# A change to a kernel

A Trainium2 kernel in raw Bass. Each change is traced through the code before it is run; then its result is given, and at the end why.

## The inputs

From the reference program:

~~~python
kernel_name = 'mk_vit_tower_cls_d1_tok_img256_r4_f965d7'
~~~

The reference program's inputs, by name, type and shape:

~~~text
x: float32 [32, 64, 64, 3]
cls_tok: float32 [1, 1, 64]
L0_tok_fc0_w: float32 [3, 32]
L0_tok_fc0_b: float32 [32]
L0_tok_sw0: float32 [32, 32, 20, 20]
L0_tok_cw0: float32 [32, 32]
L0_tok_cb0: float32 [32]
L0_tok_sw1: float32 [32, 32, 20, 20]
L0_tok_cw1: float32 [32, 32]
L0_tok_cb1: float32 [32]
L0_tok_sw2: float32 [32, 32, 20, 20]
L0_tok_cw2: float32 [32, 32]
L0_tok_cb2: float32 [32]
L0_tok_sw3: float32 [32, 32, 20, 20]
L0_tok_cw3: float32 [32, 32]
L0_tok_cb3: float32 [32]
L0_tok_fc1_w: float32 [32, 64]
L0_tok_fc1_b: float32 [64]
L0_tok_fc2_w: float32 [64, 1]
L0_tok_fc2_b: float32 [1]
L0_attn_w_qkv: float32 [64, 192]
L0_attn_b_qkv: float32 [192]
L0_attn_w_proj: float32 [64, 64]
L0_attn_b_proj: float32 [64]
L0_ffn_gate_w: float32 [64, 64]
L0_ffn_lattice_weights: float32 [64, 64, 64]
L0_ffn_out_w: float32 [64, 64]
L0_ffn_out_b: float32 [64]
L0_ffn_ln_g: float32 [64]
L0_ffn_ln_b: float32 [64]
~~~

## The kernel

This version passes the check below. Parts that the changes do not touch are left out, as marked.

~~~python
from contextlib import ExitStack
import concourse.bass as bass
from concourse import mybir
NIMG, GRID, CH, MODES, LAYERS = 32, 64, 32, 20, 4
FC = 64
RI = 2
B4 = 4
NG = 4
GIMG = B4 * NG
PASSES = NIMG // GIMG
H2 = 2
HH = GRID // H2
PIX = GRID * GRID
BANK = 512
KYG = MODES // B4
KXD = MODES // B4
MIXB = KYG * KXD
KOUT = RI * MODES
N_XT = PIX // BANK
N_TR = MODES // B4
SPK = 3
N_F = -(-KYG // SPK)
N_MIX = (MIXB + 3) // 4
N_G = MODES // B4
N_X = PIX // BANK
AHEAD = 4
SLOTS = 3
PARTS = [(0, 3), (3, KYG)]
FB = 4
TOK = GRID + 1
HEADS, HD = 8, 8
EXPERTS, TOPK = 64, 6
RADIUS = 32
EPS = 1e-5
NT = NIMG * TOK
BC = 4
NC = NIMG // BC
CT = BC * TOK
NZ = 5
ZT = NT // NZ
VH = HD + 1
LW = EXPERTS + 2
SENTINEL = -3.0e38
LB = 8
LK = NIMG // LB
ZR = 6
LN_STEP = 13
LAG = 3
TAIL_LOADS = 13
CONST_LOADS = 11
F32, BF16 = mybir.dt.float32, mybir.dt.bfloat16
ALU = mybir.AluOpType
ACT = mybir.ActivationFunctionType
AX = mybir.AxisListType
class Count:
    def __init__(self, sem, per_turn, unit=1, credit=0):
        self.sem, self.stride, self.unit, self.credit = sem, per_turn * unit, unit, credit
class Halves:
    def __init__(self, v, a, per_turn, credit=0):
        self.counts = [Count(v, per_turn // 2, credit=credit), Count(a, per_turn // 2, credit=credit)]
    def sem(self, n):
        return self.counts[n % 2].sem
class Turns:
    def __init__(self, eng, name, counts):
        self.eng, self.strides = eng, sorted({c.stride for c in counts})
        self.base = {n: eng.alloc_register(f"{name}_{n}") for n in self.strides}
        self.value = eng.alloc_register(f"{name}_value")
        self.second = eng.alloc_register(f"{name}_second")
        for r in self.base.values():
            eng.reg_mov(r, 0)
    def wait(self, count, done):
        self.eng.reg_add(self.value, self.base[count.stride], done * count.unit + count.credit)
        self.eng.wait_ge(count.sem, self.value)
    def wait_both(self, count, done, other, other_done):
        self.eng.reg_add(self.value, self.base[count.stride], done * count.unit + count.credit)
        self.eng.reg_add(self.second, self.base[other.stride], other_done * other.unit + other.credit)
        self.eng.wait_ge(count.sem, self.value)
        self.eng.wait_ge(other.sem, self.second)
    def wait_job(self, halves, n):
        self.wait(halves.counts[n % 2], n // 2 + 1)
    def wait_jobs(self, halves, n):
        self.wait_both(halves.counts[0], (n + 1) // 2, halves.counts[1], n // 2)
    def next(self):
        for n in self.strides:
            self.eng.reg_add(self.base[n], self.base[n], n)
def forward_steps(first):
    steps = []
    banks, step, lead = (0, N_TR, 0) if first else (NG * N_XT, N_XT, N_XT)
    for k in range(NG * step + lead + 3):
# ... lines 90 to 93 left out
        for stage, delay in (("turn", lead and 1), ("rows", lead and 3 or 2)):
            n, j = divmod(k - lead - delay, step)
            if 0 <= n < NG and j < N_TR:
                steps.append((stage, (n, j)))
    return steps
def inverse_steps():
    steps = [("pointwise", u) for u in range(AHEAD)] + [("modes", (0, j)) for j in range(N_G)]
    for u in range(NG * N_X + 1):
# ... lines 102 to 108 left out
        if AHEAD <= u + 2 < NG * N_X:
            steps.append(("pointwise", u + 2))
    return steps
FIRST_FORWARD, FORWARD, INVERSE = forward_steps(True), forward_steps(False), inverse_steps()
def vit_kernel(nc, xall, fc0_all, fc0_t, spec_w, conv_wb, fc1_w, fc1_b, fc2_w, fc2_b,
# ... lines 114 to 117 left out
    with ctx:
        def sb(name, shape, dt=F32):
            return ctx.enter_context(nc.sbuf_tensor(name, shape, dt))
        def sem(name):
            return ctx.enter_context(nc.semaphore(name))
        X = sb("X", [128, NG, PIX])
        XT = sb("XT", [128, 2, BANK])
        T1 = sb("T1", [128, 2, KOUT, GRID])
        T1C = sb("T1C", [128, KOUT, GRID])
        TR = sb("TR", [128, 2, B4, MODES, CH])
        SPEC = sb("SPEC", [128, KYG, MODES, RI * GIMG])
        SW = sb("SW", [128, SLOTS, B4, MODES * CH])
        MIXED = sb("MIXED", [128, MIXB * 128])
        spec_mem = SPEC[:].rearrange("p a b c -> p (a b c)")
        MODE = spec_mem[:, 0:MODES * B4 * CH].rearrange("p (y n) -> p y n", y=MODES)
        G = T1[:].rearrange("p s a b -> p s (a b)").rearrange("p s (h k) -> p s h k", k=MODES)
        GT = TR[:, 0].rearrange("p a b c -> p (a b c)")[0:H2 * KOUT, 0:4 * 4 * 128].rearrange("p (s h n) -> p s h n", s=4, h=4)
        DW = sb("DW", [128, H2 * KOUT])
        DH = sb("DH", [128, KOUT])
        EH = sb("EH", [128, GRID * RI])
        EW = sb("EW", [H2 * KOUT, H2 * GRID])
        ident = sb("ident", [128, 128])
        CWALL = sb("CWALL", [128, LAYERS, 129])
        CW = sb("CW", [128, 129])
# ... lines 142 to 147 left out
        WQKV, WP = sb("WQKV", [GRID, 3 * GRID]), sb("WP", [GRID, GRID])
        BQK, BV, BP = sb("BQK", [GRID, 2]), sb("BV", [TOK, GRID]), sb("BP", [TOK, GRID])
        GATE, WO, OB = sb("GATE", [GRID, EXPERTS]), sb("WO", [128, GRID]), sb("OB", [TOK, GRID])
        LNG, LNB = sb("LNG", [TOK, GRID]), sb("LNB", [TOK, GRID])
        HM = sb("HM", [GRID, HEADS])
        OUTSIDE = sb("OUTSIDE", [TOK, TOK])
        BAND4 = sb("BAND4", [TOK, 4 * TOK])
        XALL = X[:, NG - 1, :]
        FH = TR[:].rearrange("p r a b c -> p (r a b c)")[:, 0:2 * FB * BANK].rearrange("p (r n) -> p r n", n=BANK)
        HO = T1[:, 0].rearrange("p a b -> p (a b)")[:, 0:4 * BANK].rearrange("p (a b) -> p a b", a=4)
        PSALL = ctx.enter_context(nc.psum_tensor("PSALL", [128, 8, BANK], F32))
        PS = [PSALL[:, i, :] for i in range(8)]
# ... lines 160 to 164 left out
        NP = NG * N_X
        NF = 2 * NP
# ... lines 167 to 176 left out
        piece_in = [Count(sem(f"weights_piece_loaded{i}"), len(range(i, KYG, SLOTS)), unit=64) for i in range(SLOTS)]
        stored = [Count(sem(f"spectrum_stored{i}"), 1, unit=16 * (b - a), credit=1) for i, (a, b) in enumerate(PARTS)]
        loaded_first = [Count(sem(f"first_modes_loaded{i}"), 1, unit=64) for i in range(len(PARTS))]
        loaded = [None] + [Count(sem(f"modes_loaded{g}"), 1, unit=64) for g in range(1, NG)]
        cw_set = Count(sem("layer_weights_set"), 1)
# ... lines 182 to 189 left out
        COLUMN_COUNTS = [xt_full, t1_full, t1_ready] + xt_ready.counts
        LAYER_COUNTS = [tr_full, sp_full, sp_ready, mix_full, mix_ready, piece_used, g_full, g_ready, gt_full, gt_ready,
                        x_full, x_ready, cw_set] + tr_ready.counts + stored + loaded_first + loaded[1:] + piece_in
        PASS_COUNTS = [w0c_full, w0c_ready, co_in, fc1_full, fc1_ready, fc2_full, fc2_ready, ho_out, pass_done, w0_in]
        arena = X[:].rearrange("p g n -> p (g n)")
        H = arena[0:TOK, 0:2048].rearrange("p (b d) -> p b d", b=NIMG)
        Y = arena[0:TOK, 2048:6144].rearrange("p (b t d) -> p b t d", b=NIMG, t=2)
        TMP = arena[0:TOK, 6144:8192].rearrange("p (b d) -> p b d", b=NIMG)
        YT = arena[:, 8192:8192 + NT]
        QT = arena[0:GRID, 10272:10272 + NT]
        KT = arena[0:GRID, 12352:12352 + NT]
        V = T1[0:TOK, 0].rearrange("p a b -> p (a b)")[:, 0:NIMG * HEADS * VH].rearrange("p (b h e) -> p b h e", b=NIMG, h=HEADS)
        O = T1[0:TOK, 1].rearrange("p a b -> p (a b)")[:, 0:2048].rearrange("p (b d) -> p b d", b=NIMG)
        modes_mem = TR[:].rearrange("p r a b c -> p (r a b c)")
        KM = modes_mem[0:GRID, 0:2 * HEADS * CT].rearrange("p (r h t) -> p r h t", r=2, h=HEADS)
        sw_mem = SW[:].rearrange("p a b c -> p (a b c)")
        HT = HEADS * TOK
        PR = sw_mem[0:TOK, 0:4 * HT].rearrange("p (r h t) -> p r h t", r=4, h=HEADS)
        PT = sw_mem[0:TOK, 4 * HT:6 * HT].rearrange("p (r h t) -> p r h t", r=2, h=HEADS)
        NV = TMP
        OT = MIXED[0:GRID, 0:2 * CT].rearrange("p (r t) -> p r t", r=2)
        LG = arena[0:TOK, 12352:12352 + NIMG * LW].rearrange("p (b e) -> p b e", b=NIMG)
        LR = MIXED[0:TOK, 0:NIMG * LW].rearrange("p (b e) -> p b e", b=NIMG)
        SC = arena[0:TOK, 10272:10272 + NIMG * EXPERTS].rearrange("p (b e) -> p b e", b=NIMG)
        SC2 = T1[0:TOK].rearrange("p s a b -> p (s a b)")[:, 0:2 * NIMG * EXPERTS].rearrange("p (b t e) -> p b t e", b=NIMG, t=2)
        ZX = modes_mem[:, NT:NT + ZR * ZT].rearrange("p (r t) -> p r t", r=ZR)
        LT = modes_mem[:, 0:NT]
        SHM = sw_mem[:, 2048:2048 + NT // 2].bitcast(BF16)
        SLO = sw_mem[0:EXPERTS, 2048 + NT // 2:2048 + NT].bitcast(BF16)
        REST = sw_mem[:, 2048 + NT:2048 + NT + 2 * CT].rearrange("p (r t) -> p r t", r=2)
        WE = spec_mem[:, 0:EXPERTS // 2 * GRID].rearrange("p (e d) -> p e d", d=GRID)
        SEL = sw_mem[:, 0:2048].bitcast(BF16).rearrange("p (e n) -> p e n", n=128)
        SQ = T1[0:TOK].rearrange("p s a b -> p (s a b)")[:, 0:NIMG * GRID].rearrange("p (b d) -> p b d", b=NIMG)
        M8 = spec_mem[0:TOK, MODES * B4 * CH:MODES * B4 * CH + NIMG * 8].rearrange("p (b e) -> p b e", b=NIMG)
        smx = sb("smx", [TOK, NIMG, HEADS])
        emx = sb("emx", [TOK, NIMG, HEADS])
        rden = sb("rden", [TOK, NIMG, HEADS])
        st = sb("st", [TOK, 4, NIMG])
        h_in, tail_w = sem("tokens_loaded"), sem("tail_weights_loaded")
        we_in, sel_ready = sem("expert_weights_loaded"), sem("selector_ready")
        nv_full, nv_ready, em_ready, nw_ready = sem("outside_full"), sem("outside_ready"), sem("exp_max_ready"), sem("outside_weighed")
        ones_set = sem("ones_set")
        high_ready, rest_ready, mid_ready, lo_ready = sem("high_ready"), sem("rest_ready"), sem("middle_ready"), sem("low_ready")
        dve_step = sem("dve_step")
        var_ready, dev_ready = sem("variance_ready"), sem("deviation_ready")
        centred, squared, y_ready = sem("centred"), sem("squared"), sem("layernorm_ready")
        hb_ready, hl_ready, ob_ready = sem("residual_and_bias_ready"), sem("residual_and_shift_ready"), sem("output_bias_ready")
        chosen, weighed, ln_ready, scaled = sem("chosen"), sem("chosen_weighed"), sem("last_layernorm_ready"), sem("last_scaled")
        yt_full, yt_ready = sem("yt_full"), sem("yt_ready")
        q_full, q_ready = sem("q_full"), sem("q_ready")
        k_full, k_ready = sem("k_full"), sem("k_ready")
        v_full, v_ready = sem("v_full"), sem("v_ready")
        km_ready, s_full, s_ready = sem("masked_keys_ready"), sem("scores_full"), sem("scores_ready")
        max_ready, sub_ready, exp_ready = sem("max_ready"), sem("shifted_ready"), sem("exp_ready")
        pt_full, pt_ready = sem("pt_full"), sem("pt_ready")
        o_full, o_ready = sem("o_full"), sem("o_ready")
# ... lines 246 to 254 left out
        SPR = [PSALL[:, 2 * i:2 * i + 2, 0:4 * TOK] for i in range(2)]
        PTP = PSALL[:, 4:6, 0:4 * TOK]
        def tail_sync(sp):
            sp.dma_start(H[0:1], cls_rows).then_inc(h_in, 16)
            sp.dma_start(H[1:TOK], hid_scr.rearrange("p g r b (h w) -> h (p g r b) w", w=GRID)).then_inc(h_in, 16)
            sp.dma_start(WE, w_expert).then_inc(we_in, 16)
            for k in range(LK):
                a = slice(k * LB, (k + 1) * LB)
                sp.wait_ge(out_ready, k + 1)
                sp.dma_start(out.rearrange("b t d -> t b d")[:, a], TMP[:, a]).then_inc(out_stored, 16)
            sp.wait_ge(out_stored, 16 * LK)
        def tail_tensor(pe):
            pe.wait_ge(tail_w, 16 * TAIL_LOADS)
            def transposes(c, ready, src, width, dst, full):
                for i in range(BC):
                    m = pe.transpose(dst[0:width, i * TOK:(i + 1) * TOK], src(c * BC + i), ident[0:TOK, 0:TOK])
                m.then_inc(full, 1)
            def qkv(c):
                pe.wait_ge(yt_ready, c + 1)
                x = YT[0:GRID, c * CT:(c + 1) * CT]
                if c:
                    pe.wait_ge(q_ready, c)
                pe.matmul(PS[2][0:GRID, 0:CT], WQKV[:, 0:GRID], x, start=True, stop=True).then_inc(q_full, 1)
                if c:
                    pe.wait_ge(k_ready, c)
                pe.matmul(PS[3][0:GRID, 0:CT], WQKV[:, GRID:2 * GRID], x, start=True, stop=True).then_inc(k_full, 1)
                if c:
                    pe.wait_ge(v_ready, c)
# ... lines 283 to 287 left out
            def outside_sums(c):
                pe.wait_ge(v_ready, c + 1)
                if c >= 2:
                    pe.wait_ge(nv_ready, c - 1)
                pe.matmul(PS[5 + c % 2][0:TOK, 0:BC * GRID].rearrange("p (b h e) -> p b h e", b=BC, h=HEADS), OUTSIDE[:],
                          V[:, c * BC:(c + 1) * BC, :, 0:HD], start=True, stop=True).then_inc(nv_full, 1)
            for c in range(NC + 2):
                if c < NC:
                    pe.wait_ge(y_ready, c * BC // LB + 1)
                    if c >= 2:
                        pe.wait_ge(yt_ready, c - 1)
# ... lines 299 to 320 left out
            def turn_probs(b):
                pe.wait_ge(exp_ready, b + 1)
                if b:
                    pe.wait_ge(pt_ready, b)
                for h in range(HEADS):
                    m = pe.transpose(PTP[0:TOK, h // 4, h % 4 * TOK:(h % 4 + 1) * TOK], PR[:, b % 4, h, :],
                                     ident[0:TOK, 0:TOK])
                m.then_inc(pt_full, 1)
            def values(b):
                pe.wait_ge(pt_ready, b + 1)
                if b % BC == 0 and b:
                    pe.wait_ge(o_ready, b // BC)
                for h in range(HEADS):
                    m = pe.matmul(PS[6][0:TOK, (b % BC * HEADS + h) * VH:(b % BC * HEADS + h + 1) * VH], PT[:, b % 2, h, :],
                                  V[:, b, h, :], start=True, stop=True)
                m.then_inc(o_full, 1)
            def turn_attended(c):
                pe.wait_ge(o_ready, c + 1)
                if c:
                    pe.wait_ge(pj_ready, c)
                transposes(c, None, lambda b: O[:, b, :], GRID, PS[7], ot_full)
            def project(c):
                pe.wait_ge(ot_ready, c + 1)
                for i in range(BC):
                    m = pe.matmul(PS[7][0:TOK, i * GRID:(i + 1) * GRID], OT[:, c % 2, i * TOK:(i + 1) * TOK], WP[:],
                                  start=True, stop=True)
                m.then_inc(pj_full, 1)
# ... lines 348 to 358 left out
            for c in range(NC + 1):
                if c < NC:
                    pe.wait_ge(y_ready, LK + c * BC // LB + 1)
                    if c >= 2:
                        pe.wait_ge(yt_ready, NC + c - 1)
                    transposes(c, None, lambda b: Y[:, b].rearrange("p t d -> p (t d)"), 128, PS[c % 2], yt_full)
                if c:
                    pe.wait_ge(yt_ready, NC + c)
                    if c >= 3:
                        pe.wait_ge(lg_ready, c - 2)
                    for i in range(BC):
                        b = (c - 1) * BC + i
                        m = pe.matmul(PS[2 + (c - 1) % 2][0:TOK, i * EXPERTS:(i + 1) * EXPERTS],
                                      YT[0:GRID, b * TOK:(b + 1) * TOK], GATE[:], start=True, stop=True)
                    m.then_inc(lg_full, 1)
            pe.wait_ge(yt_ready, 2 * NC)
            for c in range(NC):
                pe.wait_ge(sc_ready, c + 1)
                if c >= 2:
                    pe.wait_ge(rest_ready, c - 1)
                transposes(c, None, lambda b: SC2[:, b].rearrange("p t e -> p (t e)"), 2 * EXPERTS, PS[c % 2], st_full)
            pe.wait_ge(rest_ready, NC)
            pe.wait_ge(lg_ready, NC)
            pe.wait_ge(we_in, 16)
            pe.wait_ge(sel_ready, 2)
            PAIRS = EXPERTS // 2
            def broadcast(n):
                z, ep = n // PAIRS, n % PAIRS
                if ep == 0:
                    chunks = -(-(z + 1) * ZT // CT)
                    pe.wait_ge(mid_ready, chunks)
                    pe.wait_ge(lo_ready, chunks)
                if n >= 4:
                    pe.wait_ge(zx_ready, n - 3)
                pe.matmul(PS[n % 4][:, 0:ZT], SEL[:, ep, :], SHM[:, z * ZT:(z + 1) * ZT], start=True, stop=False)
                pe.matmul(PS[n % 4][:, 0:ZT], SEL[0:EXPERTS, ep, :], SLO[:, z * ZT:(z + 1) * ZT],
                          start=False, stop=True).then_inc(bc_full, 1)
            def expert_products(n):
                z, ep = n // PAIRS, n % PAIRS
                pe.wait_ge(zx_ready, n + 2)
                if ep == 0 and z >= 2:
                    pe.wait_ge(lt_ready, z - 1)
                for i in range(2):
                    m = pe.matmul(PS[4 + z % 2][64 * i:64 * i + GRID, 0:ZT], WE[:, ep + i, :], ZX[:, (n + i) % ZR, :],
                                  start=(ep == 0), stop=(ep == PAIRS - 2), tile_position=(0, 64 * i), skip_group_check=True)
                m.then_inc(zx_used, 1)
# ... lines 405 to 410 left out
            for c in range(NC):
                pe.wait_ge(lt_ready, -(-(c + 1) * CT // ZT))
                if c >= 2:
                    pe.wait_ge(f_ready, c - 1)
# ... lines 415 to 419 left out
        def tail_scalar(act):
            act.wait_ge(tail_w, 16 * TAIL_LOADS)
            def feature_rows(c, rows, done):
                act.wait_ge(yt_full, done + c + 1)
                nc.scalar.copy(YT[0:rows, c * CT:(c + 1) * CT], PS[c % 2][0:rows, 0:CT]).then_inc(yt_ready, 1)
            def deviation(n, k):
                a = slice(k * LB, (k + 1) * LB)
                act.wait_ge(var_ready, n * LK + k + 1)
                nc.scalar.activation(st[:, 2, a], st[:, 1, a], ACT.Sqrt).then_inc(dev_ready, 1)
            deviation(0, 0)
            deviation(0, 1)
            feature_rows(0, GRID, 0)
            for k in range(2, LK):
                deviation(0, k)
            for c in range(NC):
                if c + 1 < NC:
                    feature_rows(c + 1, GRID, 0)
                act.wait_ge(q_full, c + 1)
                nc.scalar.activation(QT[:, c * CT:(c + 1) * CT], PS[2][0:GRID, 0:CT], ACT.Identity, bias=BQK[:, 0:1]
                                     ).then_inc(q_ready, 1)
                act.wait_ge(k_full, c + 1)
                nc.scalar.activation(KT[:, c * CT:(c + 1) * CT], PS[3][0:GRID, 0:CT], ACT.Identity, bias=BQK[:, 1:2]
                                     ).then_inc(k_ready, 1)
                if c:
# ... lines 444 to 446 left out
            def mask_keys(c, heads):
                for h in heads:
                    nc.scalar.activation(KM[:, c % 2, h, :], KT[:, c * CT:(c + 1) * CT], ACT.Copy,
                                         scale=HM[:, h:h + 1]).then_inc(km_ready, 1)
            mask_keys(0, range(HEADS))
            for i in range(LN_STEP + (LK - 1) * LB + 3):
                if i < NIMG - BC:
                    c, r = i // BC, i % BC
# ... lines 455 to 457 left out
                if 1 <= i <= NIMG:
                    b = i - 1
                    act.wait_ge(sub_ready, b + 1)
                    nc.scalar.activation(PR[:, b % 4], PR[:, b % 4], ACT.Exp).then_inc(exp_ready, 1)
                    if b % BC == BC - 1:
                        a = slice(b - BC + 1, b + 1)
                        nc.scalar.activation(emx[:, a], smx[:, a], ACT.Exp, scale=-1.0).then_inc(em_ready, 1)
                if i >= LAG and i - LAG < NIMG:
                    b = i - LAG
                    act.wait_ge(pt_full, b + 1)
                    if b >= 2:
                        act.wait_ge(o_full, b - 1)
                    nc.scalar.copy(PT[:, b % 2].rearrange("p (a h) t -> p a (h t)", a=2), PTP[0:TOK]).then_inc(pt_ready, 1)
                if i > LAG + 1 and (i - LAG - 2) % BC == BC - 1:
                    turn_out(act, (i - LAG - 2) // BC)
                if i >= LN_STEP + 2 and (i - LN_STEP - 2) % LB == 0:
                    deviation(1, (i - LN_STEP - 2) // LB)
            def exp_logits(k):
                a = slice(k * LB, (k + 1) * LB)
                act.wait_ge(le_ready, k + 1)
                nc.scalar.activation(SC[:, a], SC[:, a], ACT.Exp).then_inc(lx_ready, 1)
            for c in range(NC + 1):
                if c < NC:
                    feature_rows(c, 128, NC)
                if c:
                    a = slice((c - 1) * BC, c * BC)
                    act.wait_ge(lg_full, c)
                    nc.scalar.copy(LG[:, a, 0:EXPERTS],
                                   PS[2 + (c - 1) % 2][0:TOK, 0:BC * EXPERTS].rearrange("p (b e) -> p b e", b=BC)
                                   ).then_inc(lg_ready, 1)
                if c >= 4 and c % 2 == 0:
                    exp_logits(c // 2 - 2)
            act.wait_ge(y_ready, 2 * LK)
            nc.scalar.copy(*selector(1)).then_inc(sel_ready, 1)
            exp_logits(LK - 1)
            for c in range(NC):
                act.wait_ge(st_full, c + 1)
                nc.scalar.copy(SHM[:, c * CT:(c + 1) * CT], PS[c % 2][:, 0:CT]).then_inc(high_ready, 1)
            for z in range(NZ):
                act.wait_ge(zx_used, (z + 1) * (EXPERTS // 4))
                nc.scalar.copy(LT[:, z * ZT:(z + 1) * ZT], PS[4 + z % 2][:, 0:ZT]).then_inc(lt_ready, 1)
            for k in range(LK):
                deviation(2, k)
        def selector(half):
            r = slice(64 * half, 64 * half + EXPERTS)
            return (SEL[r].rearrange("p a n -> p (a n)").rearrange("p (e n) -> p e n", e=EXPERTS),
                    ident[r, r].unsqueeze(2).broadcast_to([EXPERTS, EXPERTS, GRID]))
        def outside_sums_out(act, c):
            act.wait_ge(nv_full, c + 1)
            nc.scalar.copy(NV[:, c * BC:(c + 1) * BC, :], PS[5 + c % 2][0:TOK, 0:BC * GRID].rearrange("p (b d) -> p b d", b=BC)
                           ).then_inc(nv_ready, 1)
        def turn_out(act, c):
            act.wait_ge(ot_full, c + 1)
            nc.scalar.copy(OT[:, c % 2, :], PS[7][0:GRID, 0:CT]).then_inc(ot_ready, 1)
        def tail_pool(pool):
            pool.wait_ge(tail_w, 16 * TAIL_LOADS)
            def square(n, k):
                a = slice(k * LB, (k + 1) * LB)
                pool.wait_ge(centred, n * LK + k + 1)
                nc.gpsimd.tensor_tensor(Y[:, a, 1, :] if n < 2 else SQ[:, a], TMP[:, a], TMP[:, a], ALU.mult).then_inc(squared, 1)
            for k in range(LK):
                square(0, k)
            nc.gpsimd.tensor_tensor(H, H, BP[:].unsqueeze(1).broadcast_to([TOK, NIMG, GRID]), ALU.add).then_inc(hb_ready, 1)
            def weigh_outside(c):
                a = slice(c * BC, (c + 1) * BC)
                pool.wait_ge(em_ready, c + 1)
                nc.gpsimd.tensor_tensor(NV[:, a].rearrange("p b (h e) -> p (b h) e", h=HEADS),
                                        NV[:, a].rearrange("p b (h e) -> p (b h) e", h=HEADS),
                                        emx[:, a].rearrange("p b h -> p (b h)").unsqueeze(2).broadcast_to([TOK, BC * HEADS, HD]),
                                        ALU.mult).then_inc(nw_ready, 1)
            pool.wait_ge(nv_ready, NC)
            for i in range(LN_STEP + (LK - 1) * LB + 2):
                if i < NIMG:
                    pool.wait_ge(max_ready, i + 1)
                    nc.gpsimd.tensor_tensor(PR[:, i % 4], PR[:, i % 4],
                                            smx[:, i, :].unsqueeze(2).broadcast_to([TOK, HEADS, TOK]),
                                            ALU.subtract).then_inc(sub_ready, 1)
                if BC <= i <= NIMG and i % BC == min(1, NIMG - i):
                    weigh_outside(i // BC - 1)
                if i > LN_STEP and (i - LN_STEP - 1) % LB == 0:
                    square(1, (i - LN_STEP - 1) // LB)
            pool.wait_ge(y_ready, 2 * LK)
            nc.gpsimd.tensor_copy(*selector(0)).then_inc(sel_ready, 1)
            for k in range(LK):
                a = slice(k * LB, (k + 1) * LB)
                pool.wait_ge(chosen, k + 1)
                pool.wait_ge(lx_ready, k + 1)
                nc.gpsimd.tensor_tensor(SC[:, a], SC[:, a], TMP[:, a], ALU.mult).then_inc(weighed, 1)
            for c in range(NC):
                t = slice(c * CT, (c + 1) * CT)
                pool.wait_ge(rest_ready, c + 1)
                nc.gpsimd.tensor_copy(SLO[:, t], REST[0:EXPERTS, c % 2]).then_inc(lo_copied, 1)
                pool.wait_ge(lo_copied, c + 1)
                nc.gpsimd.tensor_tensor(SLO[:, t], REST[0:EXPERTS, c % 2], SLO[:, t], ALU.subtract).then_inc(lo_ready, 1)
            whole = [TOK, NIMG, GRID]
            nc.gpsimd.tensor_tensor(H, H, LNB[:].unsqueeze(1).broadcast_to(whole), ALU.add).then_inc(hl_ready, 1)
            nc.gpsimd.tensor_tensor(SC, Y[:, :, 0, :], OB[:].unsqueeze(1).broadcast_to(whole), ALU.add).then_inc(ob_ready, 1)
            pool.wait_ge(hl_ready, 1)
            for k in range(LK + 1):
                if k < LK:
                    square(2, k)
                if k:
                    a = slice((k - 1) * LB, k * LB)
                    pool.wait_ge(ln_ready, k)
                    nc.gpsimd.tensor_tensor(TMP[:, a], TMP[:, a], LNG[:].unsqueeze(1).broadcast_to([TOK, LB, GRID]), ALU.mult
                                            ).then_inc(scaled, 1)
                    pool.wait_ge(scaled, k)
                    nc.gpsimd.tensor_tensor(TMP[:, a], TMP[:, a], H[:, a], ALU.add).then_inc(out_ready, 1)
        def tail_vector(dve):
            steps = [0]
            def link(ins):
                steps[0] += 1
                ins.then_inc(dve_step, 1)
                dve.wait_ge(dve_step, steps[0])
            def over(x, n=LB):
                return x.unsqueeze(2).broadcast_to([TOK, n, GRID])
            def rows(x, n):
                return x.unsqueeze(1).broadcast_to([TOK, n, GRID])
            def centre(src, k):
                a = slice(k * LB, (k + 1) * LB)
                link(nc.vector.reduce_sum(st[:, 0, a], src[:, a], AX.X))
                link(nc.vector.tensor_scalar(st[:, 0, a], st[:, 0, a], 1.0 / GRID, None, ALU.mult))
                nc.vector.tensor_tensor(TMP[:, a], src[:, a], over(st[:, 0, a]), ALU.subtract).then_inc(centred, 1)
            def deviations(squares, n, k):
                a = slice(k * LB, (k + 1) * LB)
                dve.wait_ge(squared, n * LK + k + 1)
                link(nc.vector.reduce_sum(st[:, 1, a], squares[:, a], AX.X))
                nc.vector.tensor_scalar(st[:, 1, a], st[:, 1, a], 1.0 / GRID, EPS, ALU.mult, ALU.add).then_inc(var_ready, 1)
                dve.wait_ge(dev_ready, n * LK + k + 1)
                link(nc.vector.reciprocal(st[:, 3, a], st[:, 2, a]))
                return a
            dve.wait_ge(tail_w, 16 * TAIL_LOADS)
            dve.wait_ge(h_in, 32)
            for k in range(LK + 1):
                if k < LK:
                    centre(H, k)
                if k:
                    a = deviations(Y[:, :, 1, :], 0, k - 1)
                    nc.vector.tensor_tensor(Y[:, a, 0, :], TMP[:, a], over(st[:, 3, a]), ALU.mult).then_inc(y_ready, 1)
            nc.vector.memset(V[:, :, :, HD:VH], 1.0).then_inc(ones_set, 1)
            for c in range(NC):
# ... lines 599 to 603 left out
            def attended(c):
                a = slice(c * BC, (c + 1) * BC)
                heads = lambda x: x.rearrange("p b (h e) -> p (b h) e", h=HEADS)
                sums = PS[6][0:TOK, 0:BC * HEADS * VH].rearrange("p (n e) -> p n e", e=VH)
                inverse = rden[:, a, :].rearrange("p b h -> p (b h)")
                dve.wait_ge(o_full, (c + 1) * BC)
                nc.vector.reciprocal(inverse.unsqueeze(2), sums[:, :, HD:VH])
                dve.wait_ge(nw_ready, c + 1)
                link(nc.vector.tensor_tensor(heads(O[:, a, :]), sums[:, :, 0:HD], heads(NV[:, a, :]), ALU.subtract))
                nc.vector.tensor_tensor(heads(O[:, a, :]), heads(O[:, a, :]),
                                        inverse.unsqueeze(2).broadcast_to([TOK, BC * HEADS, HD]), ALU.mult).then_inc(o_ready, 1)
            def residual(c):
                a = slice(c * BC, (c + 1) * BC)
                dve.wait_ge(pj_full, c + 1)
                if c == 0:
                    dve.wait_ge(hb_ready, 1)
                nc.vector.tensor_tensor(H[:, a, :], PS[7][0:TOK, 0:BC * GRID].rearrange("p (b d) -> p b d", b=BC),
                                        H[:, a, :], ALU.add).then_inc(pj_ready, 1)
            for i in range(LN_STEP + (LK - 1) * LB + 3):
                if i < NIMG:
                    dve.wait_ge(s_full, i + 1)
                    if i >= 4:
                        dve.wait_ge(pt_full, i - 3)
                    nc.vector.tensor_tensor(
                        PR[:, i % 4].rearrange("p (a h) t -> p a (h t)", a=2), SPR[i % 2][0:TOK],
                        BAND4[:].unsqueeze(1).broadcast_to([TOK, 2, 4 * TOK]), ALU.mult).then_inc(s_ready, 1)
                    dve.wait_ge(s_ready, i + 1)
                    nc.vector.reduce_max(smx[:, i, :], PR[:, i % 4], AX.X).then_inc(max_ready, 1)
# ... lines 632 to 639 left out
                if i >= LN_STEP + 2 and (i - LN_STEP - 2) % LB == 0:
                    k = (i - LN_STEP - 2) // LB
                    a = deviations(Y[:, :, 1, :], 1, k)
                    nc.vector.tensor_tensor(Y[:, a], TMP[:, a].unsqueeze(2).broadcast_to([TOK, LB, 2, GRID]),
                                            st[:, 3, a].unsqueeze(2).unsqueeze(3).broadcast_to([TOK, LB, 2, GRID]), ALU.mult
                                            ).then_inc(y_ready, 1)
            link(nc.vector.memset(LG[:, :, EXPERTS:LW], SENTINEL))
            def choose(k):
                a = slice(k * LB, (k + 1) * LB)
                dve.wait_ge(lg_ready, (k + 1) * LB // BC)
                for b in range(k * LB, (k + 1) * LB):
                    m = nc.vector.max(M8[:, b, :], LG[:, b, 0:EXPERTS])
                link(m)
                link(nc.vector.tensor_tensor(SC[:, a], LG[:, a, 0:EXPERTS],
                                             M8[:, a, 0:1].broadcast_to([TOK, LB, EXPERTS]), ALU.subtract))
                dve.sem_inc(le_ready, 1)
                link(nc.vector.memset(M8[:, a, TOPK:8], SENTINEL))
                for b in range(k * LB, (k + 1) * LB):
                    m = nc.vector.match_replace(LR[:, b, :], M8[:, b, :], LG[:, b, :], -SENTINEL)
                link(m)
                nc.vector.tensor_tensor(TMP[:, a], LR[:, a, 0:EXPERTS], LG[:, a, 0:EXPERTS], ALU.not_equal).then_inc(chosen, 1)
            def expert_scores(k):
                a = slice(k * LB, (k + 1) * LB)
                dve.wait_ge(weighed, k + 1)
                link(nc.vector.reduce_sum(st[:, 0, a], SC[:, a], AX.X))
                link(nc.vector.reciprocal(st[:, 3, a], st[:, 0, a]))
                for b in range(k * LB, (k + 1) * LB, BC):
                    a, twice = slice(b, b + BC), [TOK, BC, 2, EXPERTS]
                    nc.vector.tensor_tensor(SC2[:, a], SC[:, a].unsqueeze(2).broadcast_to(twice),
                                            st[:, 3, a].unsqueeze(2).unsqueeze(3).broadcast_to(twice), ALU.mult).then_inc(sc_ready, 1)
            for k in range(LK + 1):
                if k < LK:
                    choose(k)
                if k:
                    expert_scores(k - 1)
            for c in range(NC):
                t = slice(c * CT, (c + 1) * CT)
                dve.wait_ge(high_ready, c + 1)
                if c >= 2:
                    dve.wait_ge(lo_ready, c - 1)
                nc.vector.tensor_tensor(REST[:, c % 2], PS[c % 2][:, 0:CT], SHM[:, t], ALU.subtract).then_inc(rest_ready, 1)
                dve.wait_ge(rest_ready, c + 1)
                nc.vector.tensor_copy(SHM[64:128, t], REST[64:128, c % 2]).then_inc(mid_ready, 1)
            for n in range(NZ * EXPERTS // 2):
                z = n // (EXPERTS // 2)
                dve.wait_ge(bc_full, n + 1)
                if n >= ZR and n % 2 == 0:
# ... lines 687 to 689 left out
            F = SC
            dve.wait_ge(ob_ready, 1)
            for k in range(LK + 1):
                if k < LK:
                    for c in range(k * LB // BC, (k + 1) * LB // BC):
                        a = slice(c * BC, (c + 1) * BC)
                        dve.wait_ge(f_full, c + 1)
                        nc.vector.tensor_tensor(F[:, a, :], PS[6 + c % 2][0:TOK, 0:BC * GRID].rearrange("p (b d) -> p b d", b=BC),
# ... lines 698 to 705 left out
        def _(sp):
            sp.dma_start(XALL, xall).then_inc(c4_in, 16)
            for dst, src in [(DW, dft_w), (ident, ident_in), (DH, dft_h), (EH[0:KOUT], idft_h), (EH[64:64 + KOUT], idft_h),
                             (EW, idft_w), (CWALL, conv_wb), (W1, fc1_w), (B1, fc1_b), (W2, fc2_w), (B2, fc2_b)]:
                sp.dma_start(dst[:], src).then_inc(consts, 16)
# ... lines 711 to 714 left out
            def load_piece(kyg, layer):
                before = kyg - SLOTS if kyg >= SLOTS else max(range(kyg, KYG, SLOTS)) - KYG
                turn.wait(piece_used, before + 1)
                slot = kyg % SLOTS
                for j in range(B4):
                    sp.dma_start(SW[j * CH:(j + 1) * CH, slot, j, :],
                                 spec_w[bass.ds(layer, 1), kyg, j].rearrange("l c n -> (l c) n")
                                 ).then_inc(piece_in[slot].sem, 16)
            def load_coords(p):
                passes.wait(pass_done, 1)
                sp.dma_start(W0[:], fc0_all[:, bass.ds(p * NG, NG), :]).then_inc(w0_in.sem, 16)
                sp.dma_start(W0T, fc0_t[:, bass.ds(p * NG, NG), :]).then_inc(w0_in.sem, 16)
                sp.dma_start(XALL, xall).then_inc(co_in.sem, 16)
            def layer(p, l, first):
                for kyg in range(SLOTS):
                    load_piece(kyg, l)
                if first:
                    load_coords(p)
                modes = spec_scr.rearrange("k r b (y o) -> (k r) y b o", y=MODES)
                def load_modes(n, ky, count):
                    r = 64 * (n % 2)
                    for b in range(B4):
                        sp.dma_start(MODE[r:r + KOUT, ky].rearrange("p y (b o) -> p y b o", b=B4)[:, :, b],
                                     modes[:, ky, n * B4 + b]).then_inc(count.sem, 16)
                def load_part(i):
                    turn.wait(stored[i], 1)
                    load_modes(0, slice(4 * PARTS[i][0], 4 * PARTS[i][1]), loaded_first[i])
                for d in range(KYG):
                    if d + SLOTS < KYG:
                        load_piece(d + SLOTS, l)
                    turn.wait(mix_ready, -(-(d + 1) * KXD // 4))
                    sp.dma_start(
                        spec_scr.rearrange("(x q) r b (y n) -> (q r b) x y n", q=B4, y=KYG)[:, :, d],
                        MIXED[:, d * MODES * CH:(d + 1) * MODES * CH].rearrange("p (x n) -> p x n", x=KXD)
                    ).then_inc(stored[int(d >= PARTS[1][0])].sem, 16)
                    if d == PARTS[0][1]:
                        load_part(0)
                load_part(1)
                for n in range(1, NG):
                    if n >= 2:
                        turn.wait(g_full, (n - 1) * N_G)
                    load_modes(n, slice(0, MODES), loaded[n])
            with sp.Fori(0, PASSES) as p:
                layer(p, 0, True)
                turn.next()
                with sp.Fori(1, LAYERS) as l:
                    layer(p, l, False)
                    turn.next()
                for n in range(NG):
                    passes.wait(fc2_ready, 4 * (n + 1))
                    for tile in range(4):
                        qp, pr = tile // 2, tile % 2
                        sp.dma_start(
                            hid_scr[bass.ds(p, 1), n, pr].rearrange("o b (d q n) -> q (o b) d n", d=4, q=2)[qp],
                            HO[32 * tile:32 * tile + 2]).then_inc(ho_out.sem, 16)
                passes.next()
            sp.wait_ge(ho_out.sem, PASSES * NG * 64)
            tail_sync(sp)
        @block.tensor
        def _(pe):
# ... lines 775 to 781 left out
            def transpose_x(bank, x, q):
                for i in range(4):
                    c = q * BANK + i * 128
                    m = pe.transpose(bank[:, i * 128:(i + 1) * 128], x[:, c:c + 128], ident[:])
                m.then_inc(xt_full.sem, 1)
            def dft_columns(k):
                for i in range(4):
                    m = pe.matmul(t1_bank[k % 2][:, i * H2 * KOUT:(i + 1) * H2 * KOUT],
                                  XT[:, k % 2, i * 128:(i + 1) * 128], DW[:], start=True, stop=True)
                m.then_inc(t1_full.sem, 1)
# ... lines 792 to 803 left out
            def fc0_pointwise():
                turn.wait(cw_set, 1)
                for n in range(NG):
                    m = pe.matmul(xt_bank[0][:, n * 128:(n + 1) * 128], W0T[:, n, :], CW[:, 0:128], start=True, stop=True)
                m.then_inc(w0c_full.sem, 1)
            def transpose(k):
                if k < 2:
                    turn.wait(x_ready, k - 3)
                cols.wait_job(xt_ready, k - 2)
                transpose_x(xt_bank[k % 2], X[:, k // N_XT, :], k % N_XT)
            def columns(k):
                cols.wait_job(xt_ready, k)
                if k < 2:
                    turn.wait(x_ready, k - 1)
                else:
                    cols.wait(t1_ready, k - 1)
                dft_columns(k)
            def rows_onto_partitions(n, j, first):
# ... lines 822 to 830 left out
                for i in range(4):
# ... lines 832 to 836 left out
                    else:
                        m = pe.transpose(dst, T1[:, n % 2, RI * ky:RI * (ky + 1), :].rearrange("p r h -> p (r h)"), ident[:])
                m.then_inc(tr_full.sem, 1)
            def dft_rows(n, kyg):
# ... lines 841 to 891 left out
            def inverse_rows(n, j):
                m0, r = n * N_G + j, 64 * (n % 2)
                if n == 0:
                    for i, part in enumerate(PARTS):
                        if j == part[0]:
                            turn.wait(loaded_first[i], 1)
# ... lines 898 to 905 left out
            def turn_back(u):
                n, q = u // N_X, u % N_X
                if q == 0:
                    turn.wait(g_ready, (n + 1) * N_G)
                if u >= 2:
                    turn.wait(gt_ready, u - 1)
                for i in range(4):
                    hh = 4 * q + i
                    m = pe.transpose(gt_bank[u % 2][0:H2 * KOUT, i * 128:(i + 1) * 128],
                                     G[:, n % 2, H2 * RI * hh:H2 * RI * (hh + 1), :].rearrange("p a b -> p (a b)"), ident[:])
                m.then_inc(gt_full.sem, 1)
            def inverse_columns(u):
                turn.wait(gt_ready, u + 1)
                for i in range(4):
                    m = pe.matmul(x_bank[u % 4][:, i * 128:(i + 1) * 128], GT[:, u % 4, i, :], EW[:],
                                  start=False, stop=True, skip_group_check=True)
                m.then_inc(x_full.sem, 1)
# ... lines 923 to 975 left out
        def _(act):
# ... lines 977 to 985 left out
            for j in range(1, N_XT, 2):
                act.wait_ge(xt_full.sem, j + 1)
                if j >= 2:
                    act.wait_ge(t1_full.sem, 2 + j - 1)
                nc.scalar.copy(XT[:, j % 2, :], xt_bank[j % 2][:, :]).then_inc(xt_ready.sem(1), 1)
            turn, cols, passes = Turns(act, "layer", LAYER_COUNTS), Turns(act, "cols", COLUMN_COUNTS), Turns(act, "pass", PASS_COUNTS)
            def transposed(k):
                cols.wait(xt_full, k + 1)
                cols.wait(t1_full, k - 1)
                nc.scalar.copy(XT[:, k % 2, :], xt_bank[k % 2][:, :]).then_inc(xt_ready.sem(1), 1)
            def turned(n, j):
                m = n * N_TR + j
                turn.wait(tr_full, m + 1)
                turn.wait(sp_full, (n - 1) * N_F)
                nc.scalar.copy(TR[:, n % 2, :, 4 * j:4 * j + 4, :].rearrange("p b k c -> p k b c"),
                               tr_bank[m % 2][:, :].rearrange("p (k b c) -> p k b c", k=4, b=B4)
                               ).then_inc(tr_ready.sem(1), 1)
            def spectrum(n, j):
                turn.wait(sp_full, n * N_F + j + 1)
                ks = min(SPK, KYG - SPK * j)
                nc.scalar.copy(
                    SPEC[:, SPK * j:SPK * j + ks].rearrange("p k x (r b) -> p k (x r) b", r=RI)[:, :, :, n * B4:(n + 1) * B4],
                    sp_bank[j][:, 0:ks * B4 * KOUT].rearrange("p (k b n) -> p k n b", k=ks, b=B4)
                ).then_inc(sp_ready.sem, 1)
            def mixed():
                for j in range(N_MIX):
                    turn.wait(mix_full, j + 1)
                    if j == 0:
                        turn.wait_both(stored[0], 0, stored[1], 0)
                    w = min(BANK, MIXB * 128 - j * BANK)
                    nc.scalar.copy(MIXED[:, j * BANK:j * BANK + w], mix_bank[j % 2][:, 0:w]).then_inc(mix_ready.sem, 1)
            def turned_back(u):
                turn.wait(gt_full, u + 1)
                turn.wait(x_full, u + 1 - 4)
                nc.scalar.copy(GT[:, u % 4].rearrange("p h n -> p (h n)"),
                               gt_bank[u % 2][0:H2 * KOUT, :]).then_inc(gt_ready.sem, 1)
            def activated(u):
                turn.wait(x_full, u + 1)
                nc.scalar.activation(X[:, u // N_X, u % N_X * BANK:(u % N_X + 1) * BANK], x_bank[u % 4][:, :],
                                     ACT.Gelu, bias=CW[:, 128:129]).then_inc(x_ready.sem, 1)
# ... lines 1026 to 1066 left out
            def columns_out(j, q, dst):
                nc.vector.tensor_copy(dst[:, :, 8 * q:8 * q + 8],
                                      t1_bank[j % 2][:, 0:8 * KOUT].rearrange("p (h k) -> p k h", k=KOUT)
                                      ).then_inc(t1_ready.sem, 1)
# ... lines 1071 to 1081 left out
            def transposed(k):
                cols.wait(xt_full, k + 1)
                cols.wait(t1_full, k - 1)
                nc.vector.tensor_copy(XT[:, 0, :], xt_bank[0][:, :]).then_inc(xt_ready.sem(0), 1)
            def transformed(k):
                n, q = k // N_XT, k % N_XT
                cols.wait(t1_full, k + 1)
                if q == 0:
                    turn.wait(tr_full, (n - 1) * N_TR)
                columns_out(k, q, T1[:, n % 2])
            def turned(n, j):
                m = n * N_TR + j
                turn.wait(tr_full, m + 1)
                turn.wait(sp_full, (n - 1) * N_F)
                nc.vector.tensor_copy(TR[:, n % 2, :, 4 * j:4 * j + 4, :].rearrange("p b k c -> p k b c"),
                                      tr_bank[m % 2][:, :].rearrange("p (k b c) -> p k b c", k=4, b=B4)
                                      ).then_inc(tr_ready.sem(0), 1)
            def inverse_rows_out(n, j):
                m = n * N_G + j
                turn.wait(g_full, m + 1)
                if j == 0 and n >= 2:
                    turn.wait(gt_full, (n - 1) * N_X)
                nc.vector.tensor_copy(G[:, n % 2, :, 4 * j:4 * j + 4], g_bank[m % 2][:, :].rearrange("p (k r) -> p r k", k=4)
                                      ).then_inc(g_ready.sem, 1)
# ... lines 1106 to 1139 left out
        @block.gpsimd
        def _(pool):
            tail_pool(pool)
def constants():
# ... lines 1144 to 1165 left out
    return {
# ... lines 1167 to 1169 left out
        "outside": 1 - band, "band4": np.tile(band * f(HD ** -0.5), (1, 4)),
        "idft_w": idft_w.reshape(H2 * KOUT, H2 * GRID).astype(f), "ident": np.eye(128, dtype=f),
    }
def block_diagonal(w, n):
    import numpy as np
    k, m = w.shape
    out = np.zeros((n * k, n * m), w.dtype)
    for i in range(n):
        out[i * k:(i + 1) * k, i * m:(i + 1) * m] = w
    return out
def layout(inputs):
# ... lines 1181 to 1195 left out
    d["conv_wb"] = np.stack([np.concatenate([block_diagonal(tok[f"cw{i}"].T, B4), np.tile(tok[f"cb{i}"], B4)[:, None]], 1)
# ... lines 1197 to 1202 left out
    d["fc1_b"] = np.tile(tok["fc1_b"], 2)[:, None]
# ... lines 1204 to 1211 left out
    every = lambda v: np.tile(v, (TOK, 1))
    d["b_v"], d["b_proj"] = every(att["b_qkv"][2 * GRID:]), every(att["b_proj"])
    d["gate_w"], d["out_w"] = ffn["gate_w"].T, np.tile(ffn["out_w"].T, (2, 1))
    d["w_expert"] = ffn["lattice_weights"].reshape(EXPERTS // 2, 128, GRID).transpose(1, 0, 2)
    d["out_b"], d["ln_g"], d["ln_b"] = every(ffn["out_b"]), every(ffn["ln_g"]), every(ffn["ln_b"])
    d["cls_rows"] = np.tile(a["cls_tok"].reshape(1, 1, GRID), (1, NIMG, 1))
    return {k: np.ascontiguousarray(v) for k, v in d.items()}
INS = ["xall", "fc0_all", "fc0_t", "spec_w", "conv_wb", "fc1_w", "fc1_b", "fc2_w", "fc2_b",
       "w_qkv", "b_qk", "b_v", "w_proj", "b_proj", "gate_w", "w_expert", "out_w", "out_b", "ln_g", "ln_b", "cls_rows",
       "head_mask", "outside", "band4", "dft_w", "dft_h", "idft_h", "idft_w", "ident"]
def program(nc, arrays):
    args = [nc.dram_tensor(f"in_{n}", arrays[n].shape, F32, kind="ExternalInput").ap() for n in INS]
    args.append(nc.dram_tensor("spec_scr", (MODES, RI, GIMG, MODES * CH), F32).ap())
    args.append(nc.dram_tensor("hid_scr", (PASSES, NG, 2, 2, PIX), F32).ap())
    args.append(nc.dram_tensor("out", (NIMG, TOK, GRID), F32, kind="ExternalOutput").ap())
    vit_kernel(nc, *args)
def kernel(**inputs):
    import concourse.bacc as bacc
    from concourse.bass_utils import run_bass_kernel_spmd
    nc = bacc.Bacc("TRN2", target_bir_lowering=False, num_devices=1)
    arrays = layout(inputs)
    program(nc, arrays)
    r = run_bass_kernel_spmd(nc, [{f"in_{n}": arrays[n] for n in INS}], core_ids=[0])
    return r.results[0]["out"]
~~~

## The check

Each version is built for the chip and then run in the instruction-level simulator with its race detector on. The run must end, and the outputs must be finite and agree with the reference within bounds. A version can fail by a data race, a semaphore race, a deadlock, NaN or inf, wrong values, a read of memory that it has not written, or a refusal by the build. The simulator fills memory that was never written with NaN and refuses most reads of bytes that still belong to an earlier tile. The race detector takes semaphore waits and drains, with what follows from them, as order. Queue order serves between TensorE's matmuls and transposes, except in the row-tile case below; on another engine it does not order a compute instruction's write after an earlier compute instruction's read, whatever the distance. It also counts as data races, when nothing orders them, two engines on one PSUM bank and 32-partition quadrant, reads included; two matmuls from different row tiles of one tiling mode into one bank and quadrant; and two Pool instructions in which different Q7 cores both read or both write the same 16 partitions, the cores being counted from each operand's start partition. A wait on an engine's compute instruction covers its earlier compute instructions. Most reads of SBUF or PSUM bytes last written under another tensor's name are refused, padding included.

## Change 1, to the kernel above

~~~diff
--- before.py
+++ after.py
@@ -45,6 +45,7 @@
 LK = NIMG // LB
 ZR = 6
 LN_STEP = 13
+SELECTED = EXPERTS // 8
 LAG = 3
 TAIL_LOADS = 13
 CONST_LOADS = 11
@@ -214,11 +215,11 @@
         SC2 = T1[0:TOK].rearrange("p s a b -> p (s a b)")[:, 0:2 * NIMG * EXPERTS].rearrange("p (b t e) -> p b t e", b=NIMG, t=2)
         ZX = modes_mem[:, NT:NT + ZR * ZT].rearrange("p (r t) -> p r t", r=ZR)
         LT = modes_mem[:, 0:NT]
-        SHM = sw_mem[:, 2048:2048 + NT // 2].bitcast(BF16)
-        SLO = sw_mem[0:EXPERTS, 2048 + NT // 2:2048 + NT].bitcast(BF16)
-        REST = sw_mem[:, 2048 + NT:2048 + NT + 2 * CT].rearrange("p (r t) -> p r t", r=2)
+        SHM = sw_mem[:, 0:NT // 2].bitcast(BF16)
+        SLO = sw_mem[0:EXPERTS, NT // 2:NT].bitcast(BF16)
+        REST = sw_mem[:, NT:NT + 2 * CT].rearrange("p (r t) -> p r t", r=2)
         WE = spec_mem[:, 0:EXPERTS // 2 * GRID].rearrange("p (e d) -> p e d", d=GRID)
-        SEL = sw_mem[:, 0:2048].bitcast(BF16).rearrange("p (e n) -> p e n", n=128)
+        SEL = sw_mem[:, 6 * HT:6 * HT + 2048].bitcast(BF16).rearrange("p (e n) -> p e n", n=128)
         SQ = T1[0:TOK].rearrange("p s a b -> p (s a b)")[:, 0:NIMG * GRID].rearrange("p (b d) -> p b d", b=NIMG)
         M8 = spec_mem[0:TOK, MODES * B4 * CH:MODES * B4 * CH + NIMG * 8].rearrange("p (b e) -> p b e", b=NIMG)
         smx = sb("smx", [TOK, NIMG, HEADS])
@@ -380,7 +381,7 @@
             pe.wait_ge(rest_ready, NC)
             pe.wait_ge(lg_ready, NC)
             pe.wait_ge(we_in, 16)
-            pe.wait_ge(sel_ready, 2)
+            pe.wait_ge(sel_ready, 2 * SELECTED)
             PAIRS = EXPERTS // 2
             def broadcast(n):
                 z, ep = n // PAIRS, n % PAIRS
@@ -487,8 +488,6 @@
                                    ).then_inc(lg_ready, 1)
                 if c >= 4 and c % 2 == 0:
                     exp_logits(c // 2 - 2)
-            act.wait_ge(y_ready, 2 * LK)
-            nc.scalar.copy(*selector(1)).then_inc(sel_ready, 1)
             exp_logits(LK - 1)
             for c in range(NC):
                 act.wait_ge(st_full, c + 1)
@@ -498,10 +497,6 @@
                 nc.scalar.copy(LT[:, z * ZT:(z + 1) * ZT], PS[4 + z % 2][:, 0:ZT]).then_inc(lt_ready, 1)
             for k in range(LK):
                 deviation(2, k)
-        def selector(half):
-            r = slice(64 * half, 64 * half + EXPERTS)
-            return (SEL[r].rearrange("p a n -> p (a n)").rearrange("p (e n) -> p e n", e=EXPERTS),
-                    ident[r, r].unsqueeze(2).broadcast_to([EXPERTS, EXPERTS, GRID]))
         def outside_sums_out(act, c):
             act.wait_ge(nv_full, c + 1)
             nc.scalar.copy(NV[:, c * BC:(c + 1) * BC, :], PS[5 + c % 2][0:TOK, 0:BC * GRID].rearrange("p (b d) -> p b d", b=BC)
@@ -532,12 +527,17 @@
                     nc.gpsimd.tensor_tensor(PR[:, i % 4], PR[:, i % 4],
                                             smx[:, i, :].unsqueeze(2).broadcast_to([TOK, HEADS, TOK]),
                                             ALU.subtract).then_inc(sub_ready, 1)
+                if i < 2 * SELECTED:
+                    r, e = 64 * (i // SELECTED), i % SELECTED * 8
+                    pool.wait_ge(sub_ready, i + 1)
+                    nc.gpsimd.tensor_copy(SEL[r:r + EXPERTS].rearrange("p a n -> p (a n)").rearrange("p (e n) -> p e n", e=EXPERTS)[:, e:e + 8],
+                                          ident[r:r + EXPERTS, r + e:r + e + 8].unsqueeze(2).broadcast_to([EXPERTS, 8, GRID])
+                                          ).then_inc(sel_ready, 1)
+                    pool.wait_ge(sel_ready, i + 1)
                 if BC <= i <= NIMG and i % BC == min(1, NIMG - i):
                     weigh_outside(i // BC - 1)
                 if i > LN_STEP and (i - LN_STEP - 1) % LB == 0:
                     square(1, (i - LN_STEP - 1) // LB)
-            pool.wait_ge(y_ready, 2 * LK)
-            nc.gpsimd.tensor_copy(*selector(0)).then_inc(sel_ready, 1)
             for k in range(LK):
                 a = slice(k * LB, (k + 1) * LB)
                 pool.wait_ge(chosen, k + 1)
@@ -747,8 +747,7 @@
                         spec_scr.rearrange("(x q) r b (y n) -> (q r b) x y n", q=B4, y=KYG)[:, :, d],
                         MIXED[:, d * MODES * CH:(d + 1) * MODES * CH].rearrange("p (x n) -> p x n", x=KXD)
                     ).then_inc(stored[int(d >= PARTS[1][0])].sem, 16)
-                    if d == PARTS[0][1]:
-                        load_part(0)
+                load_part(0)
                 load_part(1)
                 for n in range(1, NG):
                     if n >= 2:
~~~

### Trace

1. Hunks in order.
 - `SELECTED = EXPERTS // 8` = 8.
 - SHM, SLO and REST move down by 2048 floats in `sw_mem`; SEL moves to `6 * HT`.
 - PE waits `sel_ready` for `2 * SELECTED` = 16 instead of 2.
 - ACT loses `act.wait_ge(y_ready, 2 * LK)` and its selector copy; `selector` is deleted.
 - Pool gains 16 small `tensor_copy` into SEL inside the attention loop, with waits on `sub_ready` and `sel_ready`, and loses its y_ready wait and its selector copy.
 - SP: `load_part(0)` moves from d == 3 to after the store loop.

2. Layout. SW holds 3*4*640 = 7680 floats per partition. HT = 520, NT = 2080, CT = 260. PR is 0:2080 and PT 2080:3120. SHM is now 0:1040, SLO 1040:2080, REST 2080:2600, SEL 3120:5168. SEL touches none of PR, PT, SHM, SLO or REST, and 5168 < 7680. No tensor is added, so there is no space sum. SHM and SLO now lie on PR, REST on PT slot 0.

3. Does SEL lose its early contents before the broadcasts? The printed views of `sw_mem` are PR, PT, SHM, SLO, REST and SEL; only SEL covers 3120:5168. Weight pieces go there only in the layer loop, before the tail. Contents survive.

4. Is the early SEL write ordered after the layer phase? SEL lies in weight slots 1 and 2 (2560:7680), read by PE in mix (left out) after DMAs counted by `piece_in`. Pool's first copy follows `pool.wait_ge(max_ready, i + 1)`; DVE raised that after `dve.wait_ge(s_full, i + 1)`, and s_full comes from PE's tail scores, after all layer matmuls. A wait on a PE instruction covers its earlier ones, and a matmul that reads a piece must itself have followed that piece's DMA. The exact PE wait in mix is not printed, but the diff does not alter it. `ident` has the same path: PE transposed with it long before.

5. Values. For i = 0..7, r = 0, e = 0,8,..,56; for i = 8..15, r = 64, same e. Destination: SEL[r:r+64] as 64 rows of 64x64, columns e:e+8, shape [64, 8, 64]. Source: `ident[r:r + EXPERTS, r + e:r + e + 8]` broadcast over 64. Row r+q gets 1 where the expert equals q, as the deleted `selector` gave. At i = 15: ident columns 120:128, in bounds. The loop has 13 + 24 + 2 = 39 trips, so all 16 copies run. Both operands are SBUF, so Pool may use them; the fp32-to-bf16 copy is the kind Pool already did for half 0.

6. Pool cores. Could two cores write one 16-partition group unordered? The subtract starts at partition 0 over 65 partitions, so core 4 touches partition 64. The copy with r = 64 starts at 64, so core 0 touches 64..79. That pair is the hazard the check names; the Trainium skill's GPSIMD page says that consecutive Pool instructions are no barrier between Q7 cores. Before the copy: `pool.wait_ge(sub_ready, i + 1)`; subtract i is Pool's (i+1)th increment, so it is complete, and the wait covers earlier Pool instructions. After: `pool.wait_ge(sel_ready, i + 1)`, before any other Pool instruction.

7. The instructions between two copies, besides the next trip's subtract, are weigh_outside and square. At i = 14, `(14 - 13 - 1) % 8 == 0`, so `square(1, 0)` (core 4 at partition 64 again) is issued after the sel_ready wait for 15. Trip 15 then issues its subtract and waits sub_ready 16, which covers the square before the copy at partition 64. weigh_outside at i = 9 and 13 is bracketed the same way. At trip 15 the last wait, 16, precedes the later loop. Both sides are closed.

8. Semaphore values. sel_ready is raised only by Pool, one at a time with a wait after each; PE's 16 is the total, so no other mix of increments can meet it. sub_ready is unchanged in number. The new waits are on Pool's own completed work, so they cannot create a cycle across engines.

9. SHM over PR. ACT writes SHM after `st_full`, from PE transposes issued after every `turn_probs`; PE's reads of PR are therefore finished. PR's other accesses chain through max_ready, sub_ready, exp_ready and pt_full into PE. SHM's full 128 rows are written by the copy before DVE or PE reads them.

10. SLO and REST. DVE writes REST after `high_ready`, which follows ACT's st_full wait; PT's writer was ACT and its reader PE's `values`, both earlier on that chain. Pool writes SLO after `rest_ready`, so it inherits the same order over PR slots 2 and 3. Between chunks, `lo_ready` with c - 1 still guards REST's two slots, and st/rest waits are untouched.

11. Removed waits. On ACT the next work is `exp_logits(LK - 1)`, gated by `le_ready`, raised by DVE after its linked subtract, hence after all second layernorm steps; then st_full gates SHM. On Pool, the following multiply waits `chosen` and `lx_ready`; chosen is a DVE instruction after the last `y_ready`, so SC and TMP stay ordered. PE waits y_ready itself before the gate transposes. Nothing rested on the removed ones alone.

12. load_part(0). KYG = 5, PARTS = (0,3),(3,5). Stores d = 0..2 raise stored[0] by 48 (credit 1), d = 3,4 raise stored[1] by 32. Before, part 0 was loaded after d = 3; now after d = 4. It overwrites MODE rows 0:12, floats 0:1536 of SPEC; part 1 takes 1536:2560. Later is no less ordered against mix's reads: d = 4 waits mix_ready for ceil(25/4) = 7 = N_MIX, all mix output.

13. Could the delay deadlock? SP at d = 4 needs seven mix copies; PE's `inverse_rows` needs `loaded_first[0]`. If PE entered inverse_rows before its last mix group, it would hang. ACT's `mixed()` runs all N_MIX groups in one loop, and INVERSE starts with pointwise and modes (0, j) as separate steps, with no mix step in its printed part. PE's mix is left out, and nothing printed places an inverse step inside it. Piece loads end at d = 1 (d + 3 < 5), so mix's inputs do not depend on load_part. No printed cycle exists; this is only a later start.

14. Weighing. The riskiest new access is the Pool copy at partition 64 beside instructions started at partition 0; `pool.wait_ge(sub_ready, i + 1)` and `pool.wait_ge(sel_ready, i + 1)` close it. The overlays close through st_full. The remaining doubt is the unprinted mix on PE. The forecast is that the version passes.

Verdict before the run: it passes the check (chance of passing: 91 in 100).

### Result

The version passed the check.

## Why change 1 passed

A near version failed with a data race:

~~~text
RaceCondition: Serialization hazard (Pool instruction with Q7 core 4 reading SBUF partitions 64-79 then Pool instruction with Q7 core 0 reading SBUF partitions 64-79): the earlier instruction is Pool instruction #28 and engine Pool is only synchronized with Pool instructions through #22 when the current instruction issues; two Q7 cores both reading, or both writing, the same 16 SBUF partitions at the same time can corrupt data and hang the Pool engine (seen on trn2 hardware). Make the Pool engine wait for the earlier instruction's completion before it issues the current one.
Earlier instruction:
[cut]
~~~

From that version to this one:

~~~diff
--- before.py
+++ after.py
@@ -528,11 +528,13 @@
                                             smx[:, i, :].unsqueeze(2).broadcast_to([TOK, HEADS, TOK]),
                                             ALU.subtract).then_inc(sub_ready, 1)
-                if BC <= i <= NIMG and i % BC == min(1, NIMG - i):
-                    weigh_outside(i // BC - 1)
                 if i < 2 * SELECTED:
                     r, e = 64 * (i // SELECTED), i % SELECTED * 8
+                    pool.wait_ge(sub_ready, i + 1)
                     nc.gpsimd.tensor_copy(SEL[r:r + EXPERTS].rearrange("p a n -> p (a n)").rearrange("p (e n) -> p e n", e=EXPERTS)[:, e:e + 8],
                                           ident[r:r + EXPERTS, r + e:r + e + 8].unsqueeze(2).broadcast_to([EXPERTS, 8, GRID])
                                           ).then_inc(sel_ready, 1)
+                    pool.wait_ge(sel_ready, i + 1)
+                if BC <= i <= NIMG and i % BC == min(1, NIMG - i):
+                    weigh_outside(i // BC - 1)
                 if i > LN_STEP and (i - LN_STEP - 1) % LB == 0:
                     square(1, (i - LN_STEP - 1) // LB)
~~~

The weak place is the SEL build inside the attention loop. At i = 8 the subtract covers partitions 0 to 64, so its Q7 core 4 reads partition 64. The copy then starts at `r = 64`, and its core 0 reads `ident` on partitions 64 to 79. Two cores meet on one 16-partition group.

Queue order does not separate them. The Trainium skill's GPSIMD page says consecutive Pool instructions are no barrier between cores; the message adds the rule that decides here, that two cores both reading the same 16 partitions must be ordered by a wait on completion.

`pool.wait_ge(sub_ready, i + 1)` gives that order: value 9 is the subtract of i = 8, and it covers earlier Pool work. `pool.wait_ge(sel_ready, i + 1)` holds back the next instruction, such as `weigh_outside(1)` at i = 9 or the `square(1, 0)` at i = 14.

The near version lacks both waits. Its message reports core 4, then core 0, on partitions 64-79, with Pool synchronized only through #22 while the earlier instruction is #28. The likely pair is the i = 8 subtract and its copy; the message does not name them. The near version also placed `weigh_outside` before the copy, so at i = 9 and 13 it would stand there unordered too (not run).

On a chip. No chip run of this version is shown, and a pass in the simulator leaves that open.

The trace in hindsight. The forecast was right. Step 6 decided it: it named the core 4 and core 0 overlap at partition 64 and closed it with the two waits; step 7 carried this to `weigh_outside` and `square`. Recounted: HT = 520, SEL 3120:5168, 16 copies in 39 trips, stored[0] 48 and stored[1] 32, seven mix copies.

Steps 4 and 13 rested on the left-out mix, and step 4 also on the left-out scores. The pass settles, in the simulator, that the later `load_part(0)` makes no deadlock and that the early SEL write meets no unordered weight read. The trace named no second fault.

To carry over. When a Pool instruction starting at partition 64 is placed among Pool instructions that start at 0 and reach partition 64, check for a completion wait both before and after it, even if both only read there.
